# A change to a kernel

A Trainium2 kernel in raw Bass for eight cores. Each change is traced through the code before it is run; then its result is given, and at the end why.

## The inputs

From the reference program:

~~~python
kernel_name = 'mk_sandwich_d1_jaxref_1024_8283ee'
def setup_inputs(seed: int = 0):
    np.random.seed(seed)
    _w = jnp.asarray
    def _L0_attn_setup():
        import jax, jax.numpy as jnp
        import numpy as np
        D_MODEL = 1024
        N_HEADS = 16
        HEAD_DIM = 64
        WINDOW = 512
        ROPE_BASE = 10000.0
        def _rope_tables(L, hd, dtype):
            inv_freq = 1.0 / ROPE_BASE ** (jnp.arange(0, hd, 2, dtype=jnp.float32) / hd)
            freqs = jnp.arange(L, dtype=jnp.float32)[:, None] * inv_freq[None, :]
            cos = jnp.repeat(jnp.cos(freqs), 2, axis=-1).astype(dtype)
            sin = jnp.repeat(jnp.sin(freqs), 2, axis=-1).astype(dtype)
            return (cos, sin)
        def _rotate_half(x):
            x1 = x[..., ::2]
            x2 = x[..., 1::2]
            return jnp.stack((-x2, x1), axis=-1).reshape(x.shape)
        key = jax.random.key(seed)
        k1, k2, k3 = jax.random.split(key, 3)
        x = jax.random.normal(k1, (1, 4096, D_MODEL), jnp.float32)
        w_qkv = jax.random.normal(k2, (D_MODEL, 3 * D_MODEL), jnp.float32) * 0.02
        w_out = jax.random.normal(k3, (D_MODEL, D_MODEL), jnp.float32) * 0.02
        return {'x': x, 'w_qkv': w_qkv, 'w_out': w_out}
    _L0_attn_in = _L0_attn_setup()
    def _L0_ffn_setup():
        import jax, jax.numpy as jnp
        import numpy as np
        DIM = 1024
        def _reference_tuple_inner(x, W_r, W_k, W_v, mu_r, mu_k):
            B, T, C = x.shape
            x_prev = jnp.concatenate([jnp.zeros((B, 1, C), x.dtype), x[:, :-1, :]], axis=1)
            xr = mu_r * x + (1.0 - mu_r) * x_prev
            xk = mu_k * x + (1.0 - mu_k) * x_prev
            r = jax.nn.sigmoid(jnp.einsum('btc,dc->btd', xr, W_r))
            k = jnp.einsum('btc,dc->btd', xk, W_k)
            k_act = jnp.square(jax.nn.relu(k))
            out = r * jnp.einsum('btc,dc->btd', k_act, W_v)
            new_state = x[:, -1, :]
            return (out, new_state)
        key = jax.random.key(seed)
        ks = jax.random.split(key, 6)
        B, T, C = (8, 2048, DIM)
        x = jax.random.normal(ks[0], (B, T, C), dtype=jnp.float32)
        s = 1.0 / np.sqrt(C)
        W_r = jax.random.uniform(ks[1], (C, C), jnp.float32, -s, s)
        W_k = jax.random.uniform(ks[2], (C, C), jnp.float32, -s, s)
        W_v = jax.random.uniform(ks[3], (C, C), jnp.float32, -s, s)
        mu_r = jax.random.uniform(ks[4], (C,), jnp.float32)
        mu_k = jax.random.uniform(ks[5], (C,), jnp.float32)
        return {'x': x, 'W_r': W_r, 'W_k': W_k, 'W_v': W_v, 'mu_r': mu_r, 'mu_k': mu_k}
    _L0_ffn_in = _L0_ffn_setup()
    _d = {
        "L0_attn_x": _L0_attn_in["x"],
        "L0_attn_w_qkv": _L0_attn_in["w_qkv"],
        "L0_attn_w_out": _L0_attn_in["w_out"],
        "L0_ffn_W_r": _L0_ffn_in["W_r"],
        "L0_ffn_W_k": _L0_ffn_in["W_k"],
        "L0_ffn_W_v": _L0_ffn_in["W_v"],
        "L0_ffn_mu_r": _L0_ffn_in["mu_r"],
        "L0_ffn_mu_k": _L0_ffn_in["mu_k"],
    }
    _x0 = _d["L0_attn_x"]
    _d["L0_attn_x"] = jax.random.normal(jax.random.fold_in(jax.random.key(seed), 1), (4, 4096, 1024), dtype=_x0.dtype)
    del _x0
    return _d
~~~

## The kernel

This version passes the check below. Parts that the changes do not touch are left out, as marked.

~~~python
import numpy as np
import ml_dtypes
import concourse.bass as bass
import concourse.mybir as mybir
from concourse.bass_utils import run_bass_kernel_spmd
from contextlib import ExitStack
F32 = mybir.dt.float32
BF16 = mybir.dt.bfloat16
AF = mybir.ActivationFunctionType
ALU = mybir.AluOpType
AX = mybir.AxisListType
bfloat16 = ml_dtypes.bfloat16
D = 1024
NH = 16
HD = 64
EXT = 2560
NT = 20
QT0 = 3
NQ = NT - QT0
OUT_T = 2048
MASKV = -1e30
EPS = 1e-5
R = 6
XR = 5
RV = 6
PR = 4
TS = 16
SEMS = (
    "setup", "masks", "mask0", "mask1", "consts_on", "pzero", "wk0", "wk1", "wk2", "wk3", "wv0", "wv1", "wv2", "wv3", "wq0", "wq1", "wq2", "wq3",
    "wo", "castk", "castr", "castv", "wfk", "wfr", "wfv",
    "x0", "x1", "x2r", "x3", "x4", "tab0", "tab1", "tab2", "tab3", "spA", "spB",
    "mv1", "rstd1", "xln", "mm", "free0", "free1", "free2", "free3", "free4", "free5", "free6", "free7", "nat",
    "sc", "mx", "ex", "pt0", "pt1", "pt2", "pt3", "av", "oev",
    "mv2", "rstd2", "nb2", "t1n", "x2",
    "ld0", "ld1", "ld2", "res0", "res1", "res2", "res3", "res4", "res5", "mv3", "rstd3", "xl2", "mix", "relu", "sig", "mv4", "rstd4", "nb4", "t2", "ob", "obv", "nbv", "store0", "store1", "store2", "store3", "store4", "store5",
)
MM_SLOT = {"x": -2, "k0": 1, "k1": 2, "q0": 3, "kt": 6, "q1": 6, "v0": 8, "qt": 9, "v1": 10, "ot": 40,
           "w0": 44, "w1": 47}
STEP_SLOT = {"xload": -23, "tabload": -20, "stats1": -9, "rstd1": -7, "norm1": -6, "stats2a": 45,
             "stats2b": 48, "rstd2": 48, "nb2": 50, "apply2": 51, "add2": 53, "spill": 53}
HEAD_SLOT = {
    0: {"xload": -30, "tabload": -29, "stats1": -14, "rstd1": -13, "norm1": -12, "x": -11,
        "kt": 38, "v0": 56, "v1": 57},
    1: {"xload": -29, "tabload": -19, "stats1": -13, "rstd1": -12, "norm1": -10, "x": -8,
        "kt": 39, "v0": 62, "v1": 63},
    2: {"xload": -27, "tabload": -23, "stats1": -11, "rstd1": -8, "norm1": -7, "x": -4,
        "kt": 42, "v0": 64, "v1": 65},
    3: {"xload": -25, "tabload": -21, "stats1": -9, "rstd1": -3, "norm1": -2, "x": -1,
        "k0": 37, "k1": 38, "kt": 44, "qt": 53, "v0": 66, "v1": 67},
    4: {"xload": -17, "tabload": 40, "stats1": 30, "rstd1": 31, "norm1": 32, "x": 36,
        "k0": 43, "k1": 44, "kt": 54, "qt": 56},
}
KG = 31
QG = 47
V0_SLOT = {"0": 52, "1": 53, "2": 54, "3": 56}
S_OFF = 12
EX_LAG = 2
PT_LAG = 0
AV_LAG = 8
OEV_LAG = 9
F_OFF = 328
UNITS = ([("fk", i) for i in range(8)] +
         [("fr", 0), ("fr", 1), ("fr", 2), ("fr", 3), ("fv", 0), ("fv", 1), ("fr", 4), ("fr", 5),
          ("fv", 2), ("fv", 3), ("fr", 6), ("fr", 7), ("fv", 4), ("fv", 5), ("fv", 6), ("fv", 7)])
EARLY_SLOT = {"stats3": 54, "rstd3": 56, "norm3": 57, "tx": 59}
MASK_OFF = -8
PREP = 21
ITEM_STEP = 1
ITEM_SLOT = {"ld": -8, "stats3": -2, "rstd3": -1, "norm3": 0, "tx": 3}
MIX0 = 313
MIX0_STEP = 1
MIX_LEAD = 11
OUT_LAG = {"ff": 2, "rstd4": 2, "nb4": 3, "t2": 3, "ob": 6, "store": 14, "res": -5}
WF_SLOT = {"wfk": 303, "wfr": 323, "wfv": 318}
WF_STEP = 2
CAST0 = 80
CAST_STEP = 9
FULL_SLOT = 332
SPLIT = 640
HEAD_END = 60
N_FIRST = -30
def slot_table():
    table = {}
    for t in range(NT):
        steps = {} if t < QT0 else {w: TS * t + off for w, off in {**MM_SLOT, **STEP_SLOT}.items()}
        steps.update(HEAD_SLOT.get(t, {}))
        if t < 3:
            steps.update({"k0": KG + t, "k1": KG + t})
        elif t < 5:
            steps.update({"q0": QG + t - 3, "q1": QG + t - 3})
        if t == 0:
            steps.update({"v0": V0_SLOT["3"], "v1": V0_SLOT["3"]})
        for what, n in steps.items():
            assert (what, n) not in table
            table[(what, n)] = t
    for t in range(4, 8):
        table[("mask", TS * t + MASK_OFF)] = t
    for i in range(5):
        for what, off in EARLY_SLOT.items():
            table[(what, TS * (QT0 + i) + off)] = i
    for i in range(5, 17):
        sup, o = divmod(i - 1, 4)
        for what, off in ITEM_SLOT.items():
            table[(what, F_OFF + 24 * sup - PREP + ITEM_STEP * o + off)] = i
    for c in range(8):
        table[("mix", MIX0 + MIX0_STEP * c)] = c
        for sup in range(1, 4):
            table[("mix", F_OFF + 24 * sup - MIX_LEAD + c)] = 8 * sup + c
    for sup in range(4):
        for i, (kind, j) in enumerate(UNITS):
            n = F_OFF + 24 * sup + i
            table[(kind, n)] = 8 * sup + j
            if kind == "fv":
                table[("ff", n + OUT_LAG["ff"])] = 8 * sup + j
                if j % 2 == 1:
                    for what in ("rstd4", "nb4", "t2", "ob", "store", "res"):
                        table[(what, n + OUT_LAG[what])] = 4 * sup + j // 2
    for what, n in WF_SLOT.items():
        for c in range(4):
            table[(what, n + WF_STEP * c)] = c
    for c in range(4):
        table[("vc", V0_SLOT[str(c)])] = c
    for i in range(24):
        table[("cast", CAST0 + CAST_STEP * i)] = i
    return table
AT = slot_table()
N_LAST = max(max(n for what, n in AT), TS * (NT - 1) + S_OFF + 15 + max(AV_LAG, OEV_LAG)) + 1
def tile_at(n, what):
    return AT.get((what, n))
HEAD_USES = {}
MM_ORDER = ("x", "k0", "k1", "q0", "kt", "q1", "vc", "v0", "qt", "v1", "ot", "w0", "w1", "tx", "fk", "fr", "fv")
def mm_units():
    table, uses, open_uses, count = {}, {}, {}, 0
    HEAD_USES.clear()
    for n in range(N_FIRST, N_LAST):
        for kind in MM_ORDER:
            t = tile_at(n, kind)
            if t is not None:
                if kind == "vc":
                    if t == 0:
                        for bank in (4, 5):
                            open_uses[bank] = uses.get(bank, 0)
                            uses[bank] = HEAD_USES[bank] = uses.get(bank, 0) + 1
                    continue
                if t == 0 and kind in ("v0", "v1"):
                    bank = 4 if kind == "v0" else 5
                    table[(kind, t)] = (len(table), bank, open_uses[bank])
                    continue
                if n < HEAD_END:
                    bank = (6, 7, 0, 1, 2, 3, 4, 5)[count % (6 if open_uses else 8)]
                    HEAD_USES[bank] = uses.get(bank, 0) + 1
                elif n < FULL_SLOT:
                    bank = 6 + count % 2
                else:
                    bank = (6, 7, 0, 1, 2, 3)[count % 6]
                table[(kind, t)] = (len(table), bank, uses.get(bank, 0))
                uses[bank] = uses.get(bank, 0) + 1
                count += 1
    return table
MMI = mm_units()
def rope_units():
    table = {}
    for n in range(N_FIRST, N_LAST):
        for i, kind in enumerate(("k0", "k1", "q0", "q1")):
            t = tile_at(n, kind)
            if t is not None:
                table[(t, i)] = len(table)
    return table
ROPE = rope_units()
def mm_no(kind, t):
    return MMI[(kind, t)][0] + 1
def pair_no(t, p):
    return (t - QT0) * 8 + p
def head_at(n, lag):
    t, h = divmod(n - lag - S_OFF, TS)
    return (t, h) if QT0 <= t < NT else None
def head_no(t, h):
    return (t - QT0) * 16 + h
def group_no(t, g):
    return (t - QT0) * 2 + g
def rope_no(t, i):
    return ROPE[(t, i)]
def build_nc():
    nc = bass.Bass("TRN2", target_bir_lowering=False)
    d_x = nc.dram_tensor("x_ext", [EXT, D], F32, kind="ExternalInput").ap()
    d_wqkv = nc.dram_tensor("wqkv", [D, 3 * D], F32, kind="ExternalInput").ap()
    d_wout = nc.dram_tensor("wout", [D, D], F32, kind="ExternalInput").ap()
    d_wr = nc.dram_tensor("wr", [D, D], F32, kind="ExternalInput").ap()
    d_wk = nc.dram_tensor("wk", [D, D], F32, kind="ExternalInput").ap()
    d_wv = nc.dram_tensor("wv", [D, D], F32, kind="ExternalInput").ap()
    d_tabs = nc.dram_tensor("tabs", [128, EXT], F32, kind="ExternalInput").ap()
    d_mus = nc.dram_tensor("mus", [128, 16], F32, kind="ExternalInput").ap()
    d_consts = nc.dram_tensor("consts", [128, 8], F32, kind="ExternalInput").ap()
    d_ident = nc.dram_tensor("ident", [128, 128], BF16, kind="ExternalInput").ap()
    d_mq = nc.dram_tensor("mq", [128, 5 * 640], BF16, kind="ExternalInput").ap()
    d_out = nc.dram_tensor("out", [OUT_T, D], F32, kind="ExternalOutput").ap()
    d_wff = nc.dram_tensor("wff", [3, D, D], BF16, kind="Internal").ap()
    d_spill = nc.dram_tensor("x2spill", [NQ * 128, D], F32, kind="Internal").ap()
    es = ExitStack()
    S = {n: es.enter_context(nc.semaphore(n)) for n in SEMS}
# ... lines 201 to 207 left out
    with es:
        consts = es.enter_context(nc.sbuf_tensor("sb_consts", [128, 8], F32))
        mus = es.enter_context(nc.sbuf_tensor("sb_mus", [128, 16], F32))
        ident = es.enter_context(nc.sbuf_tensor("sb_ident", [128, 128], BF16))
        wbig = es.enter_context(nc.sbuf_tensor("wbig", [128, 24 * 1024], BF16))
        CE = consts[:, 2:3]
        CH = consts[:, 3:4]
        def wslice(base, c, lo, n):
            return wbig[:, base * 8192 + c * 1024 + lo:base * 8192 + c * 1024 + lo + n]
        with ExitStack() as p1:
            def sb(name, shape, dt):
                return p1.enter_context(nc.sbuf_tensor(name, shape, dt))
# ... lines 220 to 233 left out
            PT = sb("PT", [128, PR * 1280], BF16)
# ... lines 235 to 241 left out
            st1 = sb("st1", [128, 32], F32)
# ... lines 243 to 245 left out
            PS = p1.enter_context(nc.psum_tensor("PS", [128, 4096], F32))
# ... lines 247 to 265 left out
            def mm_col(kind, t):
                return MMI[(kind, t)][1] * 512
            def empty_sem(kind, t):
                return S["free%d" % MMI[(kind, t)][1]]
            def empty_cnt(kind, t):
                return MMI[(kind, t)][2] + 1
            def wait_bank(pe, kind, t):
                bank, uses = MMI[(kind, t)][1:]
                if uses > 0:
                    pe.wait_ge(S["free%d" % bank], uses)
                if bank < 4 and uses == HEAD_USES.get(bank, 0):
                    pe.wait_ge(S["mx"], NQ * 16)
            def wait_head(pe, bank):
                if HEAD_USES.get(bank, 0) > 0:
                    pe.wait_ge(S["free%d" % bank], HEAD_USES[bank])
            def xsem(t):
                return S[("x0", "x1", "x2r", "x3", "x4")[t % XR]]
            def ptsem(pr):
                return S["pt%d" % (pr % PR)]
            def tabsem(t):
                return S["tab%d" % (t % 4)]
            def spsem(t):
                return S["spA"] if t % 2 == 0 else S["spB"]
            def odd_even_cnt(t, first):
                return 16 * ((t - first) // 2 + 1)
            def x_tile(t):
                return xb[:, (t % XR) * 1024:(t % XR) * 1024 + 1024]
            def xlt_part(t, lo, n):
                if t < 2:
                    return t1h[:, t * 1024 + lo:t * 1024 + lo + n]
                if t < 4:
                    return (onat if t == 2 else oTs)[:, lo:lo + n]
                return xlt[:, (t % 2) * 1024 + lo:(t % 2) * 1024 + lo + n]
            def stat(tab, t, k, n):
                return tab[:, (t % 2) * 16 + k:(t % 2) * 16 + k + n]
            def s_pieces(t, base):
                pieces = []
                for kb in range(5):
                    if t == QT0 and kb == 0:
                        continue
                    col = base + kb * 128
                    slot = (t - 4 + kb) % R
                    if pieces:
                        kb0, col0, n0 = pieces[-1]
                        if col0 // 512 == col // 512 and (t - 4 + kb0) % R + n0 == slot:
                            pieces[-1] = (kb0, col0, n0 + 1)
                            continue
                    pieces.append((kb, col, 1))
                return pieces
            def x2_tile(i):
                if i < 5:
                    return x_tile(i + QT0)
                j = (i - 5) % 3
                return xb[:, 2048:3072] if j == 2 else tmpAB[:, j * 1024:(j + 1) * 1024]
            def xl2_part(i, lo, n):
                if i < 5:
                    return xl2a[:, lo:lo + n]
                return kqnat[:, (i % 2) * 1024 + lo:(i % 2) * 1024 + lo + n]
            def res_tile(g):
                return (kTf if g % 6 < 3 else vf)[:, (g % 3) * 1024:(g % 3) * 1024 + 1024]
            def stat2(tab, i, k, n):
                return tab[:, (i % 2) * 16 + k:(i % 2) * 16 + k + n]
            def spilled(eng, i):
                eng.wait_ge(spsem(i + QT0), odd_even_cnt(i + QT0, QT0))
            def sync_program(sync):
                for dst, src in ((consts, d_consts), (ident, d_ident), (mus, d_mus)):
                    sync.dma_start(out=dst[:], in_=src).then_inc(S["setup"], 16)
                for n in range(N_FIRST, N_LAST):
                    at = head_at(n, PT_LAG)
                    if at is not None and at[1] % 2 == 1:
                        pr = pair_no(at[0], at[1] // 2)
                        sync.wait_ge(S["ex"], 2 * pr + 2)
# ... lines 338 to 340 left out
                        sync.dma_start_transpose(out=bass.AP(PT, b, [[PR * 1280, 128], [128, 10], [1, 128]]),
                                                 in_=Pn[:, b:b + 1280]).then_inc(ptsem(pr), 16)
                    t = tile_at(n, "xload")
                    if t is not None:
                        if t >= XR:
# ... lines 346 to 358 left out
                    if t is not None:
                        if t >= 6:
                            sync.wait_ge(S["mx"], head_no(t - 2, 15) + 1)
                        sync.dma_start(out=mqs[:, 640 * (1 + t % 2):640 * (2 + t % 2)],
                                       in_=d_mq[:, (t - 4) * 640:(t - 3) * 640]).then_inc(S["mask%d" % (t % 2)], 16)
                    t = tile_at(n, "tabload")
                    if t is not None:
                        if t >= 4:
                            done = "k1" if t - 4 < QT0 else "q1"
                            sync.wait_ge(empty_sem(done, t - 4), empty_cnt(done, t - 4))
                        sync.dma_start(out=tabs[:, (t % 4) * 128:(t % 4) * 128 + 128],
                                       in_=d_tabs[:, t * 128:(t + 1) * 128]).then_inc(tabsem(t), 16)
                    t = tile_at(n, "spill")
                    if t is not None:
                        sync.wait_ge(S["x2"], t - QT0 + 1)
                        sync.dma_start(out=d_spill[(t - 3) * 128:(t - 2) * 128, :], in_=x_tile(t)).then_inc(spsem(t), 16)
                    for m, (what, last, cast) in enumerate((("wfk", "k1", "castk"), ("wfr", "q1", "castr"),
                                                            ("wfv", "v1", "castv"))):
                        c = tile_at(n, what)
                        if c is not None:
                            if c == 0:
                                sync.wait_ge(S[cast], 128)
                                sync.wait_ge(S["mm"], mm_no(last, NT - 1))
                            region = (1, 0, 2)[m]
                            sync.dma_start(
                                out=wbig.ap().rearrange("p (m c f) -> p m c f", m=3, c=8)[:, region, 2 * c:2 * c + 2, :],
                                in_=d_wff[m].rearrange("(c p) f -> p c f", p=128)[:, 2 * c:2 * c + 2, :]).then_inc(
                                S[what], 16)
                    i = tile_at(n, "ld")
                    if i is not None:
                        spilled(sync, i)
                        if i < 7:
                            sync.wait_ge(S["nat"], rope_no(NT - 1, 3) + 1)
                        elif i == 7:
                            spilled(sync, 17 - QT0)
                        else:
                            sync.wait_ge(S["xl2"], i - 2)
                        sync.dma_start(out=x2_tile(i), in_=d_spill[i * 128:(i + 1) * 128, :]).then_inc(
                            S["ld%d" % ((i - 5) % 3)], 16)
                    g = tile_at(n, "res")
                    if g is not None:
                        spilled(sync, g + 1)
                        if g < 3:
                            sync.wait_ge(S["mx"], NQ * 16)
                        elif g < 6:
                            sync.wait_ge(S["av"], NQ * 8)
                        else:
                            sync.wait_ge(S["store%d" % (g % 6)], 16 * (g // 6))
                        sync.dma_start(out=res_tile(g), in_=d_spill[(g + 1) * 128:(g + 2) * 128, :]).then_inc(
                            S["res%d" % (g % 6)], 16)
                    g = tile_at(n, "store")
                    if g is not None:
                        if g == 15:
                            sync.wait_ge(S["obv"], 1)
                            sync.dma_start(out=d_out[g * 128:(g + 1) * 128, 0:SPLIT],
                                           in_=res_tile(g)[:, 0:SPLIT]).then_inc(S["store3"], 16)
                        lo = SPLIT if g == 15 else 0
                        sync.wait_ge(S["ob"], g + 1)
                        sync.dma_start(out=d_out[g * 128:(g + 1) * 128, lo:1024], in_=res_tile(g)[:, lo:1024]).then_inc(
                            S["store%d" % (g % 6)], 16)
                for g in range(10, 16):
                    sync.wait_ge(S["store%d" % (g % 6)], 16 * (g // 6 + 1) + (16 if g == 15 else 0))
            def transposes(pe, kind, t, src, base):
                col = 2 * mm_col(kind, t)
                for c in range(8):
                    last = pe.transpose(PSb[:, col + c * 128:col + (c + 1) * 128],
                                        src[:, base + c * 128:base + (c + 1) * 128], ident[:])
                last.then_inc(S["mm"], 1)
            def product(pe, kind, t, base, lo):
                col = mm_col(kind, t)
                for c in range(8):
                    last = pe.matmul(PSf[:, col:col + 512], xlt_part(t, c * 128, 128),
                                     wslice(base, c, lo, 512), start=(c == 0), stop=(c == 7))
                last.then_inc(S["mm"], 1)
            def inputs(pe, t):
                wait_bank(pe, "x", t)
                pe.wait_ge(S["xln"], t + 1)
                transposes(pe, "x", t, xln, (t % 2) * 1024)
            def partial(pe, kind, t, base, lo, cc):
                col = mm_col(kind, t)
                for c in (2 * cc, 2 * cc + 1):
                    last = pe.matmul(PSf[:, col:col + 512], xlt_part(t, c * 128, 128),
                                     wslice(base, c, lo, 512), start=(c == 0), stop=(c == 7))
                if cc == 3:
                    last.then_inc(S["mm"], 1)
            def head_keys(pe):
                for cc in range(4):
                    pe.wait_ge(S["wk%d" % cc], 16)
                    for t in range(3):
                        if cc == 0:
                            wait_bank(pe, "k0", t)
                            wait_bank(pe, "k1", t)
                            pe.wait_ge(empty_sem("x", t), empty_cnt("x", t))
                        partial(pe, "k0", t, 1, 0, cc)
                        partial(pe, "k1", t, 1, 512, cc)
                    if cc == 1:
                        inputs(pe, 3)
            def head_queries(pe):
                for cc in range(4):
                    pe.wait_ge(S["wq%d" % cc], 16)
                    for t in (QT0, QT0 + 1):
                        if cc == 0:
                            wait_bank(pe, "q0", t)
                            wait_bank(pe, "q1", t)
                        partial(pe, "q0", t, 0, 0, cc)
                        partial(pe, "q1", t, 0, 512, cc)
            def head_values(pe, cc):
                pe.wait_ge(S["wv%d" % cc], 16)
                if cc == 0:
                    wait_bank(pe, "v0", 0)
                    wait_bank(pe, "v1", 0)
                partial(pe, "v0", 0, 2, 0, cc)
                partial(pe, "v1", 0, 2, 512, cc)
            def scores(pe, t, h):
                no = head_no(t, h)
                if h == 0:
                    pe.wait_ge(empty_sem("kt", t), empty_cnt("kt", t))
                    pe.wait_ge(empty_sem("qt", t), empty_cnt("qt", t))
                if no >= 2:
                    pe.wait_ge(S["mx"], no - 1)
                p, odd = divmod(h, 2)
                if no < 2:
                    wait_head(pe, 2 * odd)
                    wait_head(pe, 2 * odd + 1)
                qq = qO if odd else qE
                qc = (t % 2) * 1024 + p * 128
                for kb, col, nb in s_pieces(t, odd * 1024):
                    kc = (p * R + (t - 4 + kb) % R) * 128
                    last = pe.matmul(PSf[:, col:col + nb * 128], qq[:, qc:qc + 128],
                                     kT[:, kc:kc + nb * 128], start=True, stop=True)
                last.then_inc(S["sc"], 1)
            def weighted(pe, t, p):
                pr = pair_no(t, p)
                g = p // 4
                first_kb = 1 if t == QT0 else 0
                pe.wait_ge(ptsem(pr), 16 * (pr // PR + 1))
                if p == 0:
                    pe.wait_ge(empty_sem("v1", t), empty_cnt("v1", t))
                if p % 4 == 0 and group_no(t, g) < 2:
                    wait_head(pe, 4 + g)
                if p % 4 == 0 and group_no(t, g) >= 2:
                    pe.wait_ge(S["oev"], group_no(t, g) - 1)
                for odd in range(2):
                    h = 2 * p + odd
                    col = 2048 + g * 512 + (h % 8) * 64
                    for kb in range(first_kb, 5):
                        pc = (pr % PR) * 1280 + (odd * 5 + kb) * 128
                        vc = ((t - 4 + kb) % RV) * 1024 + h * 64
                        last = pe.matmul(PSf[:, col:col + 64], PT[:, pc:pc + 128], v_nat[:, vc:vc + 64],
                                         start=(kb == first_kb), stop=(kb == 4))
                last.then_inc(S["av"], 1)
            def tensor_program(pe):
                pe.wait_ge(S["setup"], 48)
                for n in range(N_FIRST, N_LAST):
                    t = tile_at(n, "x")
                    if t is not None and t != 3:
                        inputs(pe, t)
                    t = tile_at(n, "k0")
                    if t is not None:
                        if t == 0:
                            head_keys(pe)
                        elif t > 2:
                            wait_bank(pe, "k0", t)
                            pe.wait_ge(empty_sem("x", t), empty_cnt("x", t))
                            product(pe, "k0", t, 1, 0)
                    t = tile_at(n, "k1")
                    if t is not None and t > 2:
                        wait_bank(pe, "k1", t)
                        product(pe, "k1", t, 1, 512)
                    t = tile_at(n, "q0")
                    if t is not None:
                        if t == QT0:
                            head_queries(pe)
                        elif t > QT0 + 1:
                            wait_bank(pe, "q0", t)
                            product(pe, "q0", t, 0, 0)
                    t = tile_at(n, "kt")
                    if t is not None:
                        wait_bank(pe, "kt", t)
                        pe.wait_ge(S["nat"], rope_no(t, 1) + 1)
                        transposes(pe, "kt", t, qnat if t == 1 else knat, 0)
                    t = tile_at(n, "q1")
                    if t is not None and t > QT0 + 1:
                        wait_bank(pe, "q1", t)
                        product(pe, "q1", t, 0, 512)
                    c = tile_at(n, "vc")
                    if c is not None:
                        head_values(pe, c)
                    t = tile_at(n, "v0")
                    if t is not None and t > 0:
                        wait_bank(pe, "v0", t)
                        product(pe, "v0", t, 2, 0)
                    t = tile_at(n, "qt")
                    if t is not None:
                        if t == QT0:
                            pe.wait_ge(S["consts_on"], 1)
                        wait_bank(pe, "qt", t)
                        pe.wait_ge(S["nat"], rope_no(t, 3) + 1)
                        transposes(pe, "qt", t, qnat, 0)
                    t = tile_at(n, "v1")
                    if t is not None and t > 0:
                        wait_bank(pe, "v1", t)
                        product(pe, "v1", t, 2, 512)
                    t = tile_at(n, "ot")
                    if t is not None:
                        wait_bank(pe, "ot", t)
                        pe.wait_ge(S["oev"], group_no(t, 1) + 1)
                        transposes(pe, "ot", t, onat, 0)
                    for h, kind in enumerate(("w0", "w1")):
                        t = tile_at(n, kind)
                        if t is not None:
                            if t == QT0:
                                pe.wait_ge(S["wo"], 64)
                            wait_bank(pe, kind, t)
                            pe.wait_ge(empty_sem("ot", t), empty_cnt("ot", t))
                            col = mm_col(kind, t)
                            for c in range(8):
                                last = pe.matmul(PSf[:, col:col + 512], oTs[:, c * 128:(c + 1) * 128],
                                                 wout_b[:, c * 1024 + h * 512:c * 1024 + h * 512 + 512],
                                                 start=(c == 0), stop=(c == 7))
                            last.then_inc(S["mm"], 1)
                    at = head_at(n, 0)
                    if at is not None:
                        scores(pe, *at)
                    at = head_at(n, AV_LAG)
                    if at is not None and at[1] % 2 == 1:
                        weighted(pe, at[0], at[1] // 2)
                    i = tile_at(n, "tx")
                    if i is not None:
                        wait_bank(pe, "tx", i)
                        pe.wait_ge(S["xl2"], i + 1)
                        col = 2 * mm_col("tx", i)
                        for c in range(8):
                            last = pe.transpose(PSb[:, col + c * 128:col + (c + 1) * 128], xl2_part(i, c * 128, 128),
                                                ident[:])
                        last.then_inc(S["mm"], 1)
                    u = tile_at(n, "fk")
                    if u is not None:
                        sup, j = divmod(u, 8)
                        if u == 0:
                            pe.wait_ge(S["wfk"], 64)
                        if j == 0:
                            pe.wait_ge(S["mix"], sup + 1)
                        wait_bank(pe, "fk", u)
                        col = mm_col("fk", u)
                        for c in range(8):
                            last = pe.matmul(PSf[:, col:col + 512], wslice(1, c, j * 128, 128),
                                             xk_half[sup % 2][:, c * 512:c * 512 + 512], start=(c == 0), stop=(c == 7))
                        last.then_inc(S["mm"], 1)
                    u = tile_at(n, "fr")
                    if u is not None:
                        sup, j = divmod(u, 8)
                        o, h = divmod(j, 2)
                        if u == 0:
                            pe.wait_ge(S["wfr"], 64)
                        wait_bank(pe, "fr", u)
                        col = mm_col("fr", u)
                        for c in range(8):
                            last = pe.matmul(PSf[:, col:col + 512],
                                             xr_half[sup % 2][:, c * 512 + o * 128:c * 512 + o * 128 + 128],
                                             wslice(0, c, h * 512, 512), start=(c == 0), stop=(c == 7))
                        last.then_inc(S["mm"], 1)
                    u = tile_at(n, "fv")
                    if u is not None:
                        sup, j = divmod(u, 8)
                        o, h = divmod(j, 2)
                        if u == 0:
                            pe.wait_ge(S["wfv"], 64)
                        if j == 0:
                            pe.wait_ge(empty_sem("fk", sup * 8 + 7), empty_cnt("fk", sup * 8 + 7))
                        wait_bank(pe, "fv", u)
                        col = mm_col("fv", u)
                        for c in range(8):
                            last = pe.matmul(PSf[:, col:col + 512], kaT[:, c * 512 + o * 128:c * 512 + o * 128 + 128],
                                             wslice(2, c, h * 512, 512), start=(c == 0), stop=(c == 7))
                        last.then_inc(S["mm"], 1)
            def rope(ve, kind, t, i):
                no = rope_no(t, i)
# ... lines 637 to 649 left out
            def row_max(ve, t, h):
# ... lines 651 to 654 left out
                if no == 0:
                    ve.wait_ge(S["masks"], 16)
                if 4 <= t <= 7 and h == 0:
                    ve.wait_ge(S["mask%d" % (t % 2)], 16 * (t // 2 - 1))
                if no >= 4:
# ... lines 660 to 666 left out
            def stats3(ve, i):
                if i < 5:
                    ve.wait_ge(S["x2"], i + 1)
                else:
                    ve.wait_ge(S["ld%d" % ((i - 5) % 3)], 16 * ((i - 5) // 3 + 1))
                ve.bn_stats(stat2(st3, i, 0, 6), x2_tile(i)[:, 0:512])
                ve.bn_stats(stat2(st3, i, 6, 6), x2_tile(i)[:, 512:1024])
                ve.drain()
                ve.bn_aggr(stat2(st3, i, 12, 2), stat2(st3, i, 0, 12)).then_inc(S["mv3"], 1)
            def norm3(ve, i):
                ve.wait_ge(S["rstd3"], i + 1)
                if 1 <= i < 5:
                    ve.wait_ge(S["mm"], mm_no("tx", i - 1))
                elif i >= 7:
                    ve.wait_ge(S["mm"], mm_no("tx", i - 2))
                elif i >= 5:
                    ve.wait_ge(S["mm"], mm_no("qt", NT - 1))
                ve.tensor_scalar(xl2_part(i, 0, 1024), x2_tile(i), stat2(st3, i, 12, 1),
                                 stat2(st3, i, 14, 1), ALU.subtract, ALU.mult).then_inc(S["xl2"], 1)
# ... lines 686 to 715 left out
            def ff_out(ve, u):
# ... lines 717 to 720 left out
                if u == 0:
                    ve.wait_ge(S["ex"], NQ * 16)
                if h == 0 and g >= 2:
                    ve.wait_ge(S["ob"], g - 1)
                fo = (g % 2) * 1024 + h * 512
# ... lines 726 to 732 left out
            def vector_program(ve):
                for n in range(N_FIRST, N_LAST):
# ... lines 735 to 740 left out
                    at = head_at(n, OEV_LAG)
                    if at is not None and at[1] % 8 == 7:
                        t, h = at
                        g = h // 8
# ... lines 745 to 747 left out
                        if g == 0:
                            ve.wait_ge(S["mm"], mm_no("ot", t - 1) if t > QT0 else mm_no("v1", 2))
                        ve.tensor_tensor(bass.AP(onat, g * 512, [[1024, 128], [64, 8], [1, 64]]),
                                         bass.AP(PS, 2048 + g * 512, [[4096, 128], [64, 8], [1, 64]]),
                                         bass.AP(rl, g * 8, [[16, 128], [1, 8], [0, 64]]),
                                         ALU.mult).then_inc(S["oev"], 1)
                    for i, kind in ((0, "k0"), (1, "k1"), (2, "q0"), (3, "q1")):
                        t = tile_at(n, kind)
                        if t is not None:
                            if i == 0:
                                ve.wait_ge(tabsem(t), 16 * (t // 4 + 1))
                            rope(ve, kind, t, i)
                    t = tile_at(n, "stats1")
                    if t is not None:
                        ve.wait_ge(xsem(t), 16 * (t // XR + 1))
# ... lines 763 to 765 left out
                        ve.bn_aggr(stat(st1, t, 12, 2), stat(st1, t, 0, 12)).then_inc(S["mv1"], 1)
                    t = tile_at(n, "norm1")
                    if t is not None:
                        ve.wait_ge(S["rstd1"], t + 1)
                        if t >= 2:
                            ve.wait_ge(S["mm"], mm_no("x", t - 2))
# ... lines 772 to 807 left out
            def rstd_of(sc, tab, t, done):
                sc.activation(stat(tab, t, 14, 1), stat(tab, t, 13, 1), AF.Ln, bias=CE, scale=1.0)
                sc.drain()
                sc.activation(stat(tab, t, 14, 1), stat(tab, t, 14, 1), AF.Exp, bias=0.0, scale=CH).then_inc(S[done], 1)
            def exps(sc, t, h):
# ... lines 813 to 816 left out
                if no == 0:
                    sc.wait_ge(S["pzero"], 1)
                if h % 2 == 0 and pr >= PR:
                    sc.wait_ge(ptsem(pr), 16 * (pr // PR))
                if h == 0 and t >= QT0 + 2:
                    sc.wait_ge(S["oev"], group_no(t - 2, 1) + 1)
                src = (no % 4) * 640
# ... lines 824 to 827 left out
            def x2T_out(sc, i):
# ... lines 829 to 834 left out
                else:
                    sup, o = divmod(i - 1, 4)
                    if sup >= 2 and o == 0:
                        sc.wait_ge(S["mix"], sup - 1)
                    dst = bass.AP(x2T, (sup % 2) * 4160 + 8 + o * 128, [[8320, 128], [520, 8], [1, 128]])
                sc.activation(dst, src, AF.Copy).then_inc(empty_sem("tx", i), 1)
            def kact_out(sc, u):
                sup, j = divmod(u, 8)
                col = mm_col("fk", u)
                sc.wait_ge(S["mm"], mm_no("fk", u))
                sc.activation(PSf[:, col:col + 512], PSf[:, col:col + 512], AF.Relu).then_inc(S["relu"], 1)
                sc.wait_ge(S["relu"], u + 1)
                if sup > 0 and j == 0:
                    sc.wait_ge(S["mm"], mm_no("fv", sup * 8 - 1))
                sc.activation(kaT[:, j * 512:(j + 1) * 512], PSf[:, col:col + 512],
                              AF.Square).then_inc(empty_sem("fk", u), 1)
# ... lines 851 to 863 left out
            def scalar_program(sc):
                sc.wait_ge(S["setup"], 48)
                for n in range(N_FIRST, N_LAST):
# ... lines 867 to 870 left out
                    if t is not None:
                        col = 2 * mm_col("x", t)
                        sc.wait_ge(S["mm"], mm_no("x", t))
                        sc.activation(xlt_part(t, 0, 1024), PSb[:, col:col + 1024],
                                      AF.Copy).then_inc(empty_sem("x", t), 1)
                    t = tile_at(n, "kt")
                    if t is not None:
                        col = 2 * mm_col("kt", t)
                        sc.wait_ge(S["mm"], mm_no("kt", t))
                        sc.activation(bass.AP(kT, (t % R) * 128, [[8 * R * 128, 128], [R * 128, 8], [1, 128]]),
                                      PSb[:, col:col + 1024].rearrange("p (c f) -> p c f", c=8),
                                      AF.Copy).then_inc(empty_sem("kt", t), 1)
                    for h, kind in enumerate(("v0", "v1")):
                        t = tile_at(n, kind)
                        if t is not None:
                            col = mm_col(kind, t)
                            vc = (t % RV) * 1024 + h * 512
                            sc.wait_ge(S["mm"], mm_no(kind, t))
                            if h == 0 and t - RV >= QT0 - 4 and t >= RV and t - RV + 4 >= QT0:
                                sc.wait_ge(S["av"], pair_no(min(t - RV + 4, NT - 1), 7) + 1)
                            sc.activation(v_nat[:, vc:vc + 512], PSf[:, col:col + 512],
                                          AF.Copy).then_inc(empty_sem(kind, t), 1)
                    t = tile_at(n, "qt")
                    if t is not None:
                        col = 2 * mm_col("qt", t)
                        par = (t % 2) * 1024
                        sc.wait_ge(S["mm"], mm_no("qt", t))
                        sc.activation(qE[0:64, par:par + 1024], PSb[0:64, col:col + 1024], AF.Copy)
                        sc.activation(qO[64:128, par:par + 1024], PSb[64:128, col:col + 1024],
                                      AF.Copy).then_inc(empty_sem("qt", t), 1)
                    t = tile_at(n, "ot")
                    if t is not None:
# ... lines 903 to 905 left out
                    for h, kind in enumerate(("w0", "w1")):
                        t = tile_at(n, kind)
                        if t is not None:
                            col = mm_col(kind, t)
                            sc.wait_ge(S["mm"], mm_no(kind, t))
                            if t > QT0 and h == 0:
                                sc.wait_ge(S["x2"], t - QT0)
                            sc.activation(t1[:, h * 512:h * 512 + 512], PSf[:, col:col + 512],
# ... lines 914 to 921 left out
                    if i is not None:
                        x2T_out(sc, i)
                    t = tile_at(n, "rstd1")
                    if t is not None:
                        sc.wait_ge(S["mv1"], t + 1)
                        rstd_of(sc, st1, t, "rstd1")
                    t = tile_at(n, "rstd2")
                    if t is not None:
# ... lines 930 to 954 left out
            def weight_load(gp, dst, src, sem, chunks=True):
                for c in range(4):
                    gp.dma_start(out=dst[:, 2 * c:2 * c + 2, :], in_=src[:, 2 * c:2 * c + 2, :]).then_inc(
                        S[sem + str(c) if chunks else sem], 16)
            def gpsimd_program(gp):
# ... lines 960 to 968 left out
                for n in range(N_FIRST, N_LAST):
                    for i, kind in ((0, "k0"), (1, "k1"), (2, "q0"), (3, "q1")):
                        t = tile_at(n, kind)
                        if t is not None:
                            no = rope_no(t, i)
                            toff = (no % 2) * 512
                            dst = knat if i < 2 and t != 1 else qnat
                            gp.wait_ge(empty_sem(kind, t), empty_cnt(kind, t))
                            if i == 0 and t > 1:
                                gp.wait_ge(S["mm"], mm_no("kt", 0 if t == 2 else t - 1))
                            if i == 2:
                                gp.wait_ge(S["mm"], mm_no("qt", t - 1) if t > QT0 else mm_no("kt", 1))
                            gp.tensor_tensor(dst[:, (i % 2) * 512:(i % 2) * 512 + 512], tmpA[:, toff:toff + 512],
                                             tmpB[:, toff:toff + 512], ALU.add).then_inc(S["nat"], 1)
# ... lines 983 to 997 left out
                    g = tile_at(n, "nb4")
                    if g is not None and g < 15:
                        gp.wait_ge(S["rstd4"], g + 1)
                        gp.tensor_scalar(stat2(st4, g, 15, 1), stat2(st4, g, 12, 1), stat2(st4, g, 14, 1), -1.0,
# ... lines 1002 to 1042 left out
def _consts_for(half):
    consts = np.zeros((128, 8), np.float32)
    consts[:, 2] = EPS
    consts[:, 3] = -0.5
    return consts
def _tabs_for(pos):
    p = np.maximum(pos, 0).astype(np.float64)
    inv_freq = 1.0 / 10000.0 ** (np.arange(0, HD, 2, dtype=np.float64) / HD)
    fr = p[:, None] * inv_freq[None, :]
    cos = np.cos(fr)
    sin = np.sin(fr)
    t = np.zeros((EXT, 128), np.float32)
    t[:, 0:32] = cos
    t[:, 32:64] = cos
    t[:, 64:96] = -sin
    t[:, 96:128] = sin
    return t
def _tabs_sbufmajor(t):
    out = np.zeros((128, EXT), np.float32)
    for j in range(NT):
        out[:, j * 128:(j + 1) * 128] = t[j * 128:(j + 1) * 128, :]
    return out
def _mq_for(half):
    ii = np.arange(128)
    first = np.where(ii[None, :] >= ii[:, None] + 1, 0.0, MASKV).astype(np.float32)
    diag = np.where(ii[None, :] <= ii[:, None], 0.0, MASKV).astype(np.float32)
    out = np.zeros((128, 5, 640), np.float32)
    out[:, :, 0:128] = first[:, None, :]
    out[:, :, 512:640] = diag[:, None, :]
    if half == 0:
        for q in range(4):
            out[:, q, 0:(4 - q) * 128] = MASKV
    return out.reshape(128, 5 * 640).astype(bfloat16)
# ... lines 1076 to 1088 left out
    for core in range(8):
# ... lines 1090 to 1106 left out
    for core in range(8):
# ... lines 1108 to 1111 left out
~~~

## The check

Each version is built for the chip and then run in the instruction-level simulator with its race detector on. The run must end, and the outputs must be finite and agree with the reference within bounds. A version can fail by a data race, a semaphore race, a deadlock, NaN or inf, wrong values, a read of memory that it has not written, or a refusal by the build. The simulator fills memory that was never written with NaN and refuses most reads of bytes that still belong to an earlier tile.

## Change 1, to the kernel above

~~~diff
--- before.py
+++ after.py
@@ -39,20 +39,20 @@
 STEP_SLOT = {"xload": -23, "tabload": -20, "stats1": -9, "rstd1": -7, "norm1": -6, "stats2a": 45,
              "stats2b": 48, "rstd2": 48, "nb2": 50, "apply2": 51, "add2": 53, "spill": 53}
 HEAD_SLOT = {
-    0: {"xload": -30, "tabload": -29, "stats1": -14, "rstd1": -13, "norm1": -12, "x": -11,
-        "kt": 38, "v0": 56, "v1": 57},
-    1: {"xload": -29, "tabload": -19, "stats1": -13, "rstd1": -12, "norm1": -10, "x": -8,
-        "kt": 39, "v0": 62, "v1": 63},
-    2: {"xload": -27, "tabload": -23, "stats1": -11, "rstd1": -8, "norm1": -7, "x": -4,
-        "kt": 42, "v0": 64, "v1": 65},
-    3: {"xload": -25, "tabload": -21, "stats1": -9, "rstd1": -3, "norm1": -2, "x": -1,
-        "k0": 37, "k1": 38, "kt": 44, "qt": 53, "v0": 66, "v1": 67},
-    4: {"xload": -17, "tabload": 40, "stats1": 30, "rstd1": 31, "norm1": 32, "x": 36,
-        "k0": 43, "k1": 44, "kt": 54, "qt": 56},
+    0: {"xload": -30, "tabload": -27, "stats1": -14, "rstd1": -11, "norm1": -11, "x": -9,
+        "kt": 33, "v0": 64, "v1": 64},
+    1: {"xload": -29, "tabload": -18, "stats1": -13, "rstd1": -9, "norm1": -9, "x": -5,
+        "kt": 34, "v0": 65, "v1": 65},
+    2: {"xload": -24, "tabload": -25, "stats1": -10, "rstd1": -8, "norm1": -3, "x": -3,
+        "kt": 36, "v0": 66, "v1": 66},
+    3: {"xload": -22, "tabload": -22, "stats1": -8, "rstd1": -5, "norm1": 1, "x": 3,
+        "k0": 31, "k1": 32, "kt": 40, "qt": 44, "v0": 67, "v1": 68},
+    4: {"xload": -16, "tabload": 36, "stats1": 30, "rstd1": 30, "norm1": 33, "x": 38,
+        "k0": 41, "k1": 42, "kt": 56, "q0": 45, "q1": 46, "qt": 58},
 }
-KG = 31
-QG = 47
-V0_SLOT = {"0": 52, "1": 53, "2": 54, "3": 56}
+KG = 28
+QG = 37
+V0_SLOT = {"0": 59, "1": 60, "2": 62, "3": 64}
 S_OFF = 12
 EX_LAG = 2
 PT_LAG = 0
@@ -77,7 +77,7 @@
 CAST_STEP = 9
 FULL_SLOT = 332
 SPLIT = 640
-HEAD_END = 60
+HEAD_END = 59
 N_FIRST = -30
 def slot_table():
     table = {}
@@ -86,8 +86,8 @@
         steps.update(HEAD_SLOT.get(t, {}))
         if t < 3:
             steps.update({"k0": KG + t, "k1": KG + t})
-        elif t < 5:
-            steps.update({"q0": QG + t - 3, "q1": QG + t - 3})
+        elif t == 3:
+            steps.update({"q0": QG, "q1": QG})
         if t == 0:
             steps.update({"v0": V0_SLOT["3"], "v1": V0_SLOT["3"]})
         for what, n in steps.items():
@@ -456,12 +456,11 @@
             def head_queries(pe):
                 for cc in range(4):
                     pe.wait_ge(S["wq%d" % cc], 16)
-                    for t in (QT0, QT0 + 1):
-                        if cc == 0:
-                            wait_bank(pe, "q0", t)
-                            wait_bank(pe, "q1", t)
-                        partial(pe, "q0", t, 0, 0, cc)
-                        partial(pe, "q1", t, 0, 512, cc)
+                    if cc == 0:
+                        wait_bank(pe, "q0", QT0)
+                        wait_bank(pe, "q1", QT0)
+                    partial(pe, "q0", QT0, 0, 0, cc)
+                    partial(pe, "q1", QT0, 0, 512, cc)
             def head_values(pe, cc):
                 pe.wait_ge(S["wv%d" % cc], 16)
                 if cc == 0:
@@ -529,7 +528,7 @@
                     if t is not None:
                         if t == QT0:
                             head_queries(pe)
-                        elif t > QT0 + 1:
+                        else:
                             wait_bank(pe, "q0", t)
                             product(pe, "q0", t, 0, 0)
                     t = tile_at(n, "kt")
@@ -538,7 +537,7 @@
                         pe.wait_ge(S["nat"], rope_no(t, 1) + 1)
                         transposes(pe, "kt", t, qnat if t == 1 else knat, 0)
                     t = tile_at(n, "q1")
-                    if t is not None and t > QT0 + 1:
+                    if t is not None and t > QT0:
                         wait_bank(pe, "q1", t)
                         product(pe, "q1", t, 0, 512)
                     c = tile_at(n, "vc")
~~~

### Trace

**Step 1. The hunks.**
- `HEAD_SLOT`: new slots for tiles 0..4. Touches the xb loads, tabs, st1, xln, and the order of PE units. Tile 4 now names `"q0": 45, "q1": 46`.
- `KG` 31→28, `QG` 47→37, `V0_SLOT` 59/60/62/64. Moves `head_keys`, `head_queries` and the four value chunks.
- `HEAD_END` 60→59: bank choice and `HEAD_USES`.
- `slot_table`: only tile 3 takes `QG`.
- `head_queries`: only QT0. Tile 4 goes through `product` for q0 and q1.

**Step 2. Key collisions.** Do two tiles share a key, which `assert (what, n) not in table` would refuse? x: -9,-5,-3,3,38, then 78. xload: -30,-29,-24,-22,-16, then 57. tabload: -27,-18,-25,-22,36, then 60. stats1: -14,-13,-10,-8,30. rstd1: -11,-9,-8,-5,30. norm1: -11,-9,-3,1,33. k0: 28,29,30,31,41; k1: 28,29,30,32,42. q0: 37,45; q1: 37,46. kt: 33,34,36,40,56. qt: 44,58. v0: 64..67 then 72; v1: 64,65,66,68 then 74. All are distinct, and slots 59 to 63 hold no numbered unit.

**Step 3. Banks by hand.** Order is (6,7,0,1,2,3,4,5)[count%8]. Entries are mm index / bank / earlier uses.
x0 0/6/0, x1 1/7/0, x2 2/0/0, x3 3/1/0, k0(0) 4/2/0, k1(0) 5/3/0, k0(1) 6/4/0, k1(1) 7/5/0, k0(2) 8/6/1, k1(2) 9/7/1, k0(3) 10/0/1, k1(3) 11/1/1, kt0 12/2/1, kt1 13/3/1, kt2 14/4/1, q0(3) 15/5/1, q1(3) 16/6/2, x4 17/7/2, kt3 18/0/2, k0(4) 19/1/2, k1(4) 20/2/2, qt3 21/3/2, q0(4) 22/4/2, q1(4) 23/5/2, kt4 24/6/3, qt4 25/7/3.
At 59, vc opens banks 4 and 5 with three uses each, so their `HEAD_USES` become 4. v0(0) is 26/4/3 and v1(0) 27/5/3. Then v0(1) 28/6/4, v1(1) 29/7/4, v(2) on 6 and 7 with 5, v(3) with 6.

**Step 4. Does PE increment mm in table order?** x3 is issued inside `head_keys` at `if cc == 1: inputs(pe, 3)`, after x2 and before any key group ends at cc==3: the fourth increment, as its index 3 demands. Keys end in the order t=0,1,2, k0 then k1. `head_queries` ends q0(3), q1(3). `head_values(3)` at 64 ends v0(0), v1(0) with nothing numbered between. Tile 4's q0 now takes the `else`, and q1's guard `t > QT0` admits tile 4 and excludes tile 3. No unit is issued twice or dropped.

**Step 5. Can scores or weighted meet a head use of their banks?** Bank 0 has x2, k0(3), kt3; bank 1 has x3, k1(3), k0(4); bank 2 has k0(0), kt0, k1(4); bank 3 has k1(0), kt1, qt3. Each `HEAD_USES` is 3. The first two heads call `wait_head` for 0,1 and 2,3, so free≥3 covers them all. Banks 4 and 5 wait for 4, which includes the evacuations of v0(0), v1(0). Does `uses == HEAD_USES.get(bank, 0)` catch a head unit and wait for a mx that cannot come? Head units on banks below 4 have at most 2 uses, so no. Units from 59 on use 6 and 7 until `FULL_SLOT`.

**Step 6. Open groups in one bank.** head_keys holds banks 2..7 open while x3 writes bank 1. head_queries holds 5 and 6. The value groups hold 4 and 5 from 59 to 64 while scores use 0..3; the first weighted is at 69. No second start falls in an open bank, so the written-bits rule of the Trainium skill's PSUM page is not touched.

**Step 7. Is there a cycle through PE, vector, GpSimd and scalar?** Rope numbers: k(0) 0,1; k(1) 2,3; k(2) 4,5; k(3) 6,7; q(3) 8,9; k(4) 10,11; q(4) 12,13. The rope body is left out; two tmp slots suggest a wait for the add two earlier, though that line is unseen.
GpSimd rope 4 waits for kt0. PE reaches kt0 after k0(3) (x2 and x3 evacuated) and k1(3) (x3 evacuated); kt0 itself needs rope 0 and nat≥2. None needs rope 4. Rope 6 waits for kt2, which needs bank 4 from rope 2 and nat≥6, from rope 5. q0(3) and q1(3) need ropes 3 and 4. x4 needs bank 7 from rope 5 and norm1(4), which sits on vector after rope 7 in slot order. Rope 10 waits for kt3: free0≥2 from rope 6, nat≥8 from rope 7. Rope 12 waits for qt3 at 44: bank 3 from kt1's evacuation, nat≥10 from rope 9. PE issues qt3 before q0(4). kt4 needs rope 9 and nat≥12; qt4 needs x4's evacuation and nat≥14. The printed chain closes without a cycle.

**Step 8. knat and qnat reuse.** Tile 1's keys go to qnat. q0(3) waits for kt1, q0(4) for qt3, k0(2) for kt0, k0(3) for kt2, k0(4) for kt3. With queries of tile 3 now before keys of tile 4, each wait still names the last reader of its buffer.

**Step 9. Statistics.** st1 has two parities. stats1(2) at -10 follows norm1(0) at -11; stats1(3) at -8 follows norm1(1) at -9; stats1(4) at 30 follows norm1(2) at -3. On scalar, rstd1(1) at -9 follows the evacuation of x0, which needs norm1(0) and so rstd1(0) at -11: no circle. rstd1(3) at -5 follows x1's evacuation, which needs norm1(1) and rstd1(1). At 30, scalar waits mv1≥5 while vector runs ropes up to 5 first, none needing a later scalar step by the printed lines. xln reuse: norm1(4) waits for x2, norm1(3) for x1.

**Step 10. Operands of tile 4's queries.** Are weights and input written before `product(pe, "q0", 4, 0, 0)`? All four wq waits were taken on PE at 37. xlt for tile 4 is covered by `pe.wait_ge(empty_sem("x", t), empty_cnt("x", t))` at k0(4), slot 41. Tables: rope k0(4) waits tab0≥32, and the reload at 36 waits for k1(0), the last reader of the old table since tile 0 has no query.

**Step 11. Late value products.** Tiles 0..3 sit in t1h, onat and oTs until 68. onat's first overwrite waits `mm_no("v1", 2)`. oTs is overwritten at 88, after mm for ot3, past v1(3). v0(3) at 67 needs free6≥6 from scalar's slot 66, and v1(3) at 68 needs free7≥6 from the same slot; scalar there needs only exps of heads whose scores PE already issued. weighted(3,0) at 69 waits for v1(3)'s evacuation at 68. Scalar's FIFO puts the earlier v_nat writes before it.

**Step 12. Unseen parts.** The lines that raise consts_on and pzero, and those of rope, row_max and exps, are left out; nothing is concluded from them.

**Step 13. Weighing.** No fault was found. The riskiest new access is the tile 4 query on banks 4 and 5, just before the value groups open there. `wait_bank(pe, "v0", 0)` with 3 uses closes it, and `wait_head` with 4 protects weighted. A pass is forecast, with the remaining risk in the left-out lines.

Verdict before the run: it passes the check (chance of passing: 88 in 100).

### Result

The version passed the check.

## Why change 1 passed

A near version failed with a data race:

~~~text
RaceCondition: Single-core race (core 0)
WRITE(st1) without proper synchronization with prior op READ(st1) which is Activation instruction #1, but this WRITE is only synchronized with Activation instructions through #0.
Prior Instruction I-8465 : ACT Activation out=[dt.float32@st1_set+14:[[32, 128], [1, 1]]] in=[dt.float32@st1_set+13:[[32, 128], [1, 1]], dt.float32@sb_consts_set+2:[[8, 128], [1, 1]], 1, 0] func=ActivationFunctionType.Ln 
Current Instruction I-6434 : DVE BNStatsAggregate out=[dt.float32@st1_set+12:[[32, 128], [1, 2]]] in=[dt.float32@st1_set:[[32, 128], [1, 12]]]  update:S[mv1]++1
~~~

From that version to this one:

~~~diff
--- before.py
+++ after.py
@@ -44,7 +44,7 @@
     1: {"xload": -29, "tabload": -18, "stats1": -13, "rstd1": -9, "norm1": -9, "x": -5,
         "kt": 34, "v0": 65, "v1": 65},
-    2: {"xload": -24, "tabload": -25, "stats1": -11, "rstd1": -8, "norm1": -3, "x": -3,
+    2: {"xload": -24, "tabload": -25, "stats1": -10, "rstd1": -8, "norm1": -3, "x": -3,
         "kt": 36, "v0": 66, "v1": 66},
-    3: {"xload": -22, "tabload": -22, "stats1": -10, "rstd1": -5, "norm1": 1, "x": 3,
+    3: {"xload": -22, "tabload": -22, "stats1": -8, "rstd1": -5, "norm1": 1, "x": 3,
         "k0": 31, "k1": 32, "kt": 40, "qt": 44, "v0": 67, "v1": 68},
     4: {"xload": -16, "tabload": 36, "stats1": 30, "rstd1": 30, "norm1": 33, "x": 38,
~~~

`st1` has two 16-column halves, chosen by `t % 2`, so tile 2 reuses tile 0's half. `bn_aggr` of tile 2 writes columns 12 and 13 while the ScalarE `AF.Ln` of tile 0 reads column 13. No wait is attached to that write. The order comes only from an earlier vector wait, `ve.wait_ge(S["rstd1"], t + 1)` in `norm1` of tile 0, which the following Exp meets through `.then_inc(S[done], 1)`.

Here `stats1` of tile 2 is at -10 and `norm1` of tile 0 at -11, so the wait comes first. In the near version both were at -11, and `vector_program` handles `stats1` before `norm1` within a slot. The write was issued before the wait. The message fits exactly: BNStatsAggregate writes `st1_set+12`, two columns, against the Ln reading `st1_set+13`.

Tile 3 had the same fault there: `stats1` at -10 before `norm1` of tile 1 at -9. It is now at -8. The message names only the tile 0/2 pair. The kernel before the change had -11 after -12, and -9 after -10. The rule, that a write needs a wait already taken on the other engine's read, comes from the message; the slot order comes from the code.

The trace in hindsight. The forecast was right. Step 9 decided it: it found two parities and placed `stats1(2)` at -10 after `norm1(0)` at -11, and `stats1(3)` at -8 after `norm1(1)` at -9. It did not quote the `rstd1` wait there or note that `stats1` precedes `norm1` within a slot.

Step 5 is false in "Units from 59 on use 6 and 7 until `FULL_SLOT`": `v0` and `v1` of tile 0, at 64, use banks 4 and 5, as step 3 lists. Its conclusion stands.

Step 7 rested partly on the left-out rope body, and steps 11 and 12 touch left-out `exps` and `scalar_program` lines. The pass settles those doubts for the simulator; a chip was not run.

To carry over. When slots of a software pipeline move, check for each two-deep statistics buffer that the new write falls after the wait covering the other engine's last read, including the statement order inside an equal slot.
